# A change to a kernel

A Trainium2 kernel in raw Bass. Each change is traced through the code before it is run; then its result is given, and at the end why.

## The inputs

From the reference program:

~~~python
kernel_name = 'mk_xattn_ffn_d1_seqx_r4_c6ec25'
~~~

The reference program's inputs, by name, type and shape:

~~~text
x: float32 [16, 128, 256]
ctx_1024: float32 [16, 128, 256]
L0_xattn_wqg: float32 [256]
L0_xattn_bqg: float32 [256]
L0_xattn_wkg: float32 [256]
L0_xattn_bkg: float32 [256]
L0_xattn_wvg: float32 [256]
L0_xattn_bvg: float32 [256]
L0_xattn_wql: float32 [256]
L0_xattn_bql: float32 [256]
L0_xattn_wkl: float32 [256]
L0_xattn_bkl: float32 [256]
L0_xattn_wvl: float32 [256]
L0_xattn_bvl: float32 [256]
L0_xattn_wp: float32 [256]
L0_xattn_bp: float32 [256]
L0_ffn_gate_w: float32 [256, 8]
L0_ffn_w1: float32 [8, 256, 1024]
L0_ffn_b1: float32 [8, 1024]
L0_ffn_w2: float32 [8, 1024, 256]
L0_ffn_b2: float32 [8, 256]
~~~

## The kernel

This version passes the check below. Parts that the changes do not touch are left out, as marked.

~~~python
from contextlib import ExitStack
import concourse.bass as bass
from concourse import mybir
ALU = mybir.AluOpType
ACT = mybir.ActivationFunctionType
AX = mybir.AxisListType
F32 = mybir.dt.float32
I32 = mybir.dt.int32
BF16 = mybir.dt.bfloat16
F16 = mybir.dt.float16
P = 128
EPS = 1e-5
BIG = 3.0e38
PARAMS = 20
def after(eng, sem, value):
    if value > 0:
        eng.wait_ge(sem, value)
def xattn_moe_kernel(nc, x, ctx_in, ctx_t, q_rows, ck, vcol, bias9, gate, w1, b1x, w2, out):
    T, _, D = x.shape
    E = w1.shape[0]
    C = D // P
    F = w1.shape[2] // C
    FC = F // P
    NH = 4
    HD = D // NH
    TOKENS = T * P
    NB = 2 * TOKENS // P + E - 1
    ROWS = TOKENS + P
    SCALE = float(D) ** -0.5
    XSCALE = 256.0
    WSCALE = 2.0 ** 14
    NV = 4
    xn_dram = nc.dram_tensor("xn_rows", (ROWS, D + E), F32, kind="Internal").ap()
    with ExitStack() as ctx:
        def sb(name, shape, dt=F32):
            return ctx.enter_context(nc.sbuf_tensor(name, shape, dt))
        def sem(name):
            return ctx.enter_context(nc.semaphore(name))
        PIECE = 1024
        HALF = 2 * PIECE
        SLOT = 4 * PIECE
        SPARE = E
        W = sb("W", [P, E + 1, SLOT])
# ... lines 44 to 47 left out
        wsq = sb("wsq", [P, 3 * E])
# ... lines 49 to 55 left out
        EXPP = sb("EXPP", [P, E, PARAMS])
        slot_par = sb("slot_par", [P, E + 1, PARAMS])
        XP = sb("XP", [P, 3, PARAMS])
        XR = sb("XR", [P, 2 * HALF])
        X = XR[:, 0:T * D].rearrange("p (t d) -> p t d", t=T)
        XS = XR[:, :].rearrange("p (n x) -> p n x", n=2)
        XW = [XS[:, n, :].bitcast(F16).rearrange("p (c r f) -> p c r f", c=C, r=2) for n in range(2)]
        def carver(whole):
            used = [0]
            def piece(*shape):
                n = 1
                for s in shape:
                    n *= s
                a = whole[:, used[0]:used[0] + n]
                used[0] += n
                names = "abcd"[:len(shape)]
                return a.rearrange(f"p ({' '.join(names)}) -> p {' '.join(names)}", **dict(zip(names, shape)))
            return piece
# ... lines 74 to 77 left out
        CX = early(NV, D)
# ... lines 79 to 81 left out
        GROUP = 8
# ... lines 83 to 85 left out
        KW = att(2, D)
        KB = att(2, D)
# ... lines 88 to 92 left out
        vT = att(NV, NH, P)
# ... lines 94 to 109 left out
        XG = rout(3, D + E)
        XT = rout(2 * C * P)[:, :].bitcast(F16).rearrange("p (n r c t) -> p n r c t", n=2, r=2, c=C)
# ... lines 112 to 114 left out
        Y = rout(2, D)
        iotaBX = shared[:, 6400:6400 + NB * T].bitcast(F16).rearrange("p (b t) -> p b t", b=NB)
# ... lines 117 to 119 left out
        V = late(NB * T)[:, :].bitcast(F16).rearrange("p (b t) -> p b t", b=NB)
# ... lines 121 to 123 left out
        ones32 = sb("ones32", [P, P])
# ... lines 125 to 128 left out
        GW = sb("GW", [P, C, E])
        vcols = sb("vcols", [P, 2 * NH + C])
        half = sb("half", [P, 1])
# ... lines 132 to 137 left out
        rs2 = sb("rs2", [P, 2, 2])
# ... lines 139 to 172 left out
        ps = [ctx.enter_context(nc.psum_tensor(f"bank{n}", [P, 512], F32)) for n in range(8)]
        pS = [ps[n][:, 0:4 * HD].rearrange("p (c g e) -> p c g e", c=C, g=2) for n in range(2)]
        ex = [ps[n][:, 4 * HD:8 * HD].rearrange("p (a e) -> p a e", e=HD) for n in range(2)]
        QW = ps[2][:, :].rearrange("p (g d) -> p g d", g=2)
        QB = ps[3][:, :].rearrange("p (g d) -> p g d", g=2)
        pAT = ps[4][:, 0:D].rearrange("p (c d) -> p c d", c=C)
        pO = ps[5][:, 0:D]
        pL = ps[6][:, 0:T * E].rearrange("p (t e) -> p t e", e=E)
        pXT = ps[6][:, 2 * P:2 * P + D].rearrange("p (c n) -> p c n", c=C)
        pBack = ps[5][:, 0:T * E]
        pCount = ps[5][:, T * E:2 * T * E]
        pGram = ps[7][:, :].rearrange("p (e f) -> p e f", f=P)
        pGram2 = [ps[n][:, 0:P] for n in range(3)]
        pSum = ps[7][:, 0:3 * E]
        pTok = ps[4][:, 0:NB]
        pHT = [[ps[2 * n + m][:, :].rearrange("p (c n) -> p c n", n=P) for m in range(2)] for n in range(2)]
        pY = [ps[4][:, 0:D], ps[5][:, 0:D]]
        pGT = ps[6][:, 0:D].rearrange("p (c n) -> p c n", c=C)
        x_in = [sem(f"x_in{n}") for n in range(5)]
        c_in = [sem(f"c_in{n}") for n in range(NV)]
        vt_in = [sem(f"vt_in{n}") for n in range(NV)]
        rows_in, v_in, g_in, b1_in, bias_in = (sem("rows_in"), sem("v_in"), sem("g_in"), sem("b1_in"), sem("bias_in"))
        w_in = [sem(f"w_in{n}") for n in range(4)]
# ... lines 196 to 200 left out
        x1_out = sem("x1_out")
        filled, made, eye_step = sem("filled"), sem("made"), sem("eye_step")
        spread, wp_ok = sem("spread"), sem("wp_ok")
        kw_in, kb_in = sem("kw_in"), sem("kb_in")
        b1sq_ok, gram_ok, trace_ok = sem("b1sq_ok"), sem("gram_ok"), sem("trace_ok")
        gram2_ok, trace2_ok = sem("gram2_ok"), sem("trace2_ok")
        wsum_mm, scale_step, scale1_ok = sem("wsum_mm"), sem("scale_step"), sem("scale1_ok")
        wsum2_mm, scale2_step, scale2_ok = sem("wsum2_mm"), sem("scale2_step"), sem("scale2_ok")
        st1a, st1, rs1a, rs1_ok = sem("st1a"), sem("st1"), sem("rs1a"), sem("rs1_ok")
        st2a, st2, rs2a, rs2b, rs2_ok = sem("st2a"), sem("st2"), sem("rs2a"), sem("rs2b"), sem("rs2_ok")
        var_last, inv_last = sem("var_last"), sem("inv_last")
        qmul, q_ok, kmul, k_ok = sem("qmul"), sem("q_ok"), sem("kmul"), sem("k_ok")
        s_ok, max_ok, exp_ok, inv_ok, pr_ok = sem("s_ok"), sem("max_ok"), sem("exp_ok"), sem("inv_ok"), sem("pr_ok")
        vt_ok, at_ok, as_ok, o_ok, x1_ok = sem("vt_ok"), sem("at_ok"), sem("as_ok"), sem("o_ok"), sem("x1_ok")
        xn_ok, xt_ok, xts_ok, l_ok = sem("xn_ok"), sem("xt_ok"), sem("xts_ok"), sem("l_ok")
        route = sem("route")
        gap_ok, gate_exp, mask_ok, rank_ok = sem("gap_ok"), sem("gate_exp"), sem("mask_ok"), sem("rank_ok")
# ... lines 218 to 227 left out
        waited_sp, waited_act = sem("waited_sp"), sem("waited_act")
        FIRST, LAST = -2, T + 4
        CONVERTED = 4 * E
        MADE = 10
        FETCH = (0, 1, 2, 4, 5, 6, 8, 9, 10, 12, 13, 14, 15, 16, 17, 18)
        PRODUCT = (3, 4, 5, 7, 8, 9, 11, 12)
        SUMS1 = 14
        def rs1_calls(t):
            return 1 if t == 0 else 2 + t // 4
        def piece(slot, n, part=None):
            at = n * PIECE
            if part is None:
                return W[:, slot, at:at + PIECE]
            return Wh[:, slot, 2 * at + part * PIECE:2 * at + (part + 1) * PIECE]
        def whole(a):
            return a.rearrange("p a x -> p (a x)")
        def params_of(b):
            return slot_par[:, SPARE, :] if b < 4 else XP[:, b % 3, :]
        def par_uses(b):
            return (b - 4) // 3 + 1
        block = ctx.enter_context(nc.Block())
        @block.sync
        def _(sp):
            def load_x(a, b, n):
                sp.dma_start(X[:, a:b, :], x[a:b].rearrange("t p d -> p t d")).then_inc(x_in[n], 16)
            def load_ctx(t):
                sp.dma_start(CX[:, t % NV, :], ctx_in[t]).then_inc(c_in[t % NV], 16)
            def load_vt(t):
                sp.dma_start(vT[:, t % NV].rearrange("p h n -> p (h n)"), ctx_t[t]).then_inc(vt_in[t % NV], 16)
            load_x(0, 1, 0)
            load_ctx(0)
# ... lines 259 to 323 left out
        def _(pool):
            pool.dma_start(vcols[:, :], vcol).then_inc(v_in, 16)
            pool.dma_start(GW[:, :, :].rearrange("p c e -> p (c e)"), gate).then_inc(g_in, 16)
            pool.dma_start(EXPP[:, :, :], b1x).then_inc(b1_in, 16)
            pool.wait_ge(filled, 11)
            pool.affine_select(out=ident[:, :], in_=ident[:, :], compare_op=ALU.not_equal, fill=1.0, base=0,
                               pattern=[[-1, P]], channel_multiplier=1).then_inc(made, 1)
            pool.affine_select(out=notri[:, :], in_=notri[:, :], compare_op=ALU.is_ge, fill=-1.0, base=-1,
                               pattern=[[1, P]], channel_multiplier=-1).then_inc(made, 1)
            pool.iota(iotaE[:, :], pattern=[[1, E]], base=-E, channel_multiplier=0,
                      allow_small_or_imprecise_dtypes=True).then_inc(made, 1)
            pool.iota(iota8[:, :], pattern=[[1, E]], base=0, channel_multiplier=0,
                      allow_small_or_imprecise_dtypes=True).then_inc(made, 1)
            pool.iota(slotno[:, :], pattern=[[0, 1]], base=0, channel_multiplier=1,
                      allow_small_or_imprecise_dtypes=True).then_inc(made, 1)
            pool.iota(tokid[:, :, :], pattern=[[0, 2], [P, T]], base=-TOKENS, channel_multiplier=1,
                      allow_small_or_imprecise_dtypes=True).then_inc(made, 1)
            def attention(i):
                t = i - 2
                if 0 <= t < T - 2:
                    n = t % 2
                    var, mean, inv, nmr = mv2[:, n, 1:2], mv2[:, n, 0:1], rs2[:, n, 0:1], rs2[:, n, 1:2]
                    pool.wait_ge(st2, t + 1)
                    after(pool, xn_ok, t - 1)
                    pool.tensor_tensor(inv, var, eps[:, :], ALU.add).then_inc(rs2a, 1)
                    pool.wait_ge(rs2a, t + 1)
                    pool.tensor_tensor(inv, inv, half[:, :], ALU.pow).then_inc(rs2b, 1)
                    pool.wait_ge(rs2b, t + 1)
                    pool.tensor_scalar(nmr, mean, inv, -1.0, ALU.mult, ALU.mult).then_inc(rs2_ok, 1)
                t = i + 2
                for t in (0, 1) if i == FIRST else (t,) if 1 < t < T else ():
                    pool.wait_ge(c_in[t % NV], 16 * (t // NV + 1))
                    if t == 0:
                        factors(0, 1)
                        pool.wait_ge(kw_in, 16)
                    after(pool, s_ok, t - 1)
                    c = CX[:, t % NV, :].rearrange("p (o d) -> p o d", o=1).broadcast_to([P, 2, D])
                    pool.tensor_tensor(k[:, t % 2], c, KW, ALU.mult).then_inc(kmul, 1)
                    if t == 0:
                        pool.wait_ge(kb_in, 16)
                    pool.wait_ge(kmul, t + 1)
                    pool.tensor_tensor(k[:, t % 2], k[:, t % 2], KB, ALU.add).then_inc(k_ok, 1)
                for at, a, b in ((-2, 1, 4), (1, 4, 8), (5, 8, 12), (9, 12, 16)):
                    if i == at:
                        factors(a, b)
            calls = [0]
            def factors(a, b):
                calls[0] += 1
                inv = rs1[:, a:b]
                pool.wait_ge(st1, b)
                pool.tensor_tensor(inv, mv1[:, a:b, 1:2].rearrange("p t o -> p (t o)"),
                                   eps[:, :].broadcast_to([P, b - a]), ALU.add).then_inc(rs1a, 1)
                pool.wait_ge(rs1a, calls[0])
                pool.tensor_tensor(inv, inv, half[:, :].broadcast_to([P, b - a]), ALU.pow).then_inc(rs1_ok, 1)
            for i in range(FIRST, T):
                attention(i)
            pool.iota(iotaB128[:, :], pattern=[[P, NB]], base=0, channel_multiplier=0,
                      allow_small_or_imprecise_dtypes=True).then_inc(made, 1)
            pool.iota(eyeE[:, :, :], pattern=[[1, E], [-1, E]], base=0, channel_multiplier=0,
                      allow_small_or_imprecise_dtypes=True).then_inc(eye_step, 1)
            pool.wait_ge(eye_step, 1)
            pool.tensor_scalar(eyeE[:, :, :], eyeE[:, :, :], 0.0, None, ALU.is_equal).then_inc(made, 1)
            pool.wait_ge(bias_placed, 16 * 3)
            pool.iota(iotaR, pattern=[[1, P], [0, GROUP]], base=0, channel_multiplier=0,
                      allow_small_or_imprecise_dtypes=True).then_inc(made, 1)
            for t in range(T - 2, T):
                pool.wait_ge(var_last, t - T + 3)
                pool.tensor_tensor(rs2[:, t % 2, 0:1], rs2[:, t % 2, 0:1], half[:, :], ALU.pow).then_inc(inv_last, 1)
                if t == T - 2:
                    pool.iota(iotaBX, pattern=[[1, NB], [0, 2 * T]], base=0, channel_multiplier=0,
                              allow_small_or_imprecise_dtypes=True).then_inc(made, 1)
            pool.wait_ge(mask_ok, 1)
            pool.wait_ge(gate_exp, 1)
            pool.tensor_tensor(tmpB, mk[1], ew.rearrange("p (t o) -> p t o", o=1).broadcast_to([P, T, E]), ALU.mult)\
                .then_inc(comb_step, 1)
            pool.wait_ge(comb_step, 1)
            pool.tensor_tensor(tmpB, tmpB, mk[0], ALU.add).then_inc(comb_step, 1)
            pool.wait_ge(comb_step, 2)
            pool.wait_ge(den_ok, 2)
# ... lines 403 to 410 left out
            for i in range(-2, NB + 2):
# ... lines 412 to 419 left out
                if 0 <= b:
                    after(pool, added, 16 * b)
                    pool.wait_ge(ys_ok, b + 1)
                    pool.indirect_dma_start(out=out,
                                            out_offset=bass.IndirectOffsetOnAxis(ap=row_of[:, b:b + 1], axis=0),
                                            in_=Y[:, b % 2, :], in_offset=None, compute_op=ALU.add,
                                            bounds_check=ROWS - 1, oob_is_err=True).then_inc(added, 16)
        @block.scalar
        def _(act):
# ... lines 429 to 431 left out
            act.wait_ge(v_in, 16)
            act.activation(vcols[:, 2 * NH:], vcols[:, 2 * NH:], ACT.Copy, scale=2.0).then_inc(wp_ok, 1)
            def normalised(t):
                if 0 <= t < T - 2:
                    act.wait_ge(rs2_ok, t + 1)
                    after(act, xn_out[t % NV], 16 * (t // NV))
                    after(act, xt_ok, t - NV + 1)
                    act.activation(xn[:, t % NV, :], X[:, t, :], ACT.Identity, bias=rs2[:, t % 2, 1:2],
                                   scale=rs2[:, t % 2, 0:1]).then_inc(xn_ok, 1)
            def transposed(t):
                if 0 <= t < T:
                    act.wait_ge(xt_ok, t + 1)
                    after(act, l_ok, t)
                    act.activation(xnT, pXT, ACT.Copy).then_inc(xts_ok, 1)
            def copied(t):
                if 0 <= t < T:
                    act.wait_ge(at_ok, t + 1)
                    after(act, o_ok, t)
                    act.activation(aT, pAT, ACT.Copy).then_inc(as_ok, 1)
            def exponentials(t):
                if 0 <= t < T:
                    n = t % 2
                    act.wait_ge(max_ok, t + 1)
                    for a in range(4):
                        act.activation(ex[n][:, a, :], pS[n][:, a // 2, a % 2, :], ACT.Exp, bias=nmax[:, n, a:a + 1],
                                       accum_out=rsum[:, n, a:a + 1]).then_inc(exp_ok, 1)
            def values(t):
                if 0 <= t < T:
                    act.wait_ge(vt_in[t % NV], 16 * (t // NV + 1))
                    for h in range(NH):
                        act.activation(vT[:, t % NV, h, :], vT[:, t % NV, h, :], ACT.Identity,
                                       bias=vcols[:, NH + h:NH + h + 1], scale=vcols[:, h:h + 1]).then_inc(vt_ok, 1)
            for i in range(FIRST, T - 2):
                copied(i - 1)
                exponentials(i)
                normalised(i - 2)
                transposed(i - 3)
                values(i + 1)
            copied(T - 3)
            exponentials(T - 2)
            exponentials(T - 1)
            normalised(T - 4)
            transposed(T - 5)
            copied(T - 2)
            values(T - 1)
            copied(T - 1)
            transposed(T - 4)
            normalised(T - 3)
            transposed(T - 3)
            transposed(T - 2)
            def square_sums(e):
                act.wait_ge(gram2_ok, e + 1)
                act.activation(pGram2[e % 3], pGram2[e % 3], ACT.Relu, accum_out=wsq[:, 2 * E + e:2 * E + e + 1])\
                   .then_inc(trace2_ok, 1)
            def high(n, src, dst, scales):
                act.activation(whole(piece(dst, n, 0)), whole(piece(src, n)), ACT.Copy,
                               scale=scales).then_inc(high_ok, 1)
            def params(src, dst):
                act.activation(slot_par[:, dst, :], EXPP[:, src, :], ACT.Copy).then_inc(param_ok, 1)
            def biases(src, dst):
                act.activation(B2s[0:3, dst, :], B2[0:3, src, :], ACT.Copy, scale=y_scale[0:3, src]).then_inc(b2_ok, 1)
            square_sums(0)
            transposed(T - 1)
            for e in range(1, 4):
                square_sums(e)
            act.wait_ge(gap_ok, 1)
            act.activation(ew, sel, ACT.Exp).then_inc(gate_exp, 1)
            act.wait_ge(gate_exp, 1)
            act.activation(idle[:, :], sel[:, 0:1], ACT.Gelu).then_inc(gelu_set, 1)
            for e in range(4, E):
                square_sums(e)
            act.wait_ge(comb_ok, 1)
            act.dma_start(xn_dram[0:TOKENS, D:D + E].rearrange("(t p) e -> p t e", p=P), comb).then_inc(comb_out, 16)
            act.wait_ge(scale1_ok, 3)
            act.wait_ge(perm_ok, 1)
            act.wait_ge(bias_placed, 16 * 3)
            act.wait_ge(bias_zero, 3)
            for n in range(NV):
                act.wait_ge(xn_out[n], 16 * (T // NV))
            held = {"src": bass.ds(act.value_load(perm[0:1, 1:2], min_val=0, max_val=E - 1), 1)}
            spare_slot = slice(SPARE, SPARE + 1)
            for n in range(2):
                high(n, held["src"], spare_slot, wscale[:, 0, held["src"]])
            act.wait_ge(scale2_ok, 3)
            act.wait_ge(ohr_ok, 2 * T // GROUP)
            params(held["src"], spare_slot)
            for n in range(2, 4):
                high(n, held["src"], spare_slot, wscale[:, 1, held["src"]])
            for i in range(-1, NB + 1):
                b = i + 1
# ... lines 522 to 559 left out
        def _(dve):
            def col(a):
                return a.rearrange("p (e o) -> p e o", o=1).broadcast_to([P, E, E])
            def stats(t):
                dve.bn_stats(st6[:, 0, t % 2, :], X[:, t, :]).then_inc(st1a, 1)
            def aggregate(t):
                dve.wait_ge(st1a, t + 1)
                dve.bn_aggr(mv1[:, t, :], st6[:, 0, t % 2, :]).then_inc(st1, 1)
            def traces(r):
                dve.wait_ge(gram_ok, 4 * (r + 1))
                dve.tensor_reduce(wsq[:, 4 * r:4 * r + 4], pGram, AX.X, ALU.max).then_inc(trace_ok, 1)
            dve.memset(ones32[:, :], 1.0).then_inc(filled, 1)
            dve.memset(scale_row, SCALE).then_inc(filled, 1)
            dve.memset(half[:, :], -0.5).then_inc(filled, 1)
            dve.memset(eps[:, :], EPS).then_inc(filled, 1)
            dve.memset(pr, 0.0).then_inc(filled, 1)
# ... lines 576 to 596 left out
            def power_of(cols, step, first):
                bits = wpow2[:, cols]
                dve.tensor_scalar(bits, wsum[:, cols].bitcast(I32), 0x7F800000, 1, ALU.bitwise_and, ALU.arith_shift_right)\
                   .then_inc(step, 1)
                dve.wait_ge(step, first + 1)
                dve.tensor_scalar(bits, bits, -1.0, float(0x5F000000), ALU.mult, ALU.add).then_inc(step, 1)
                dve.wait_ge(step, first + 2)
                dve.tensor_scalar(bits, bits, 0x7F800000, None, ALU.bitwise_and).then_inc(step, 1)
                dve.wait_ge(step, first + 3)
                dve.tensor_scalar(winv[:, cols], bits, -1.0, float(0x7F000000), ALU.mult, ALU.add).then_inc(step, 1)
            up, down = wpow2[:, :].bitcast(F32), winv[:, :].bitcast(F32)
            def scales_of_first():
                dve.wait_ge(wsum_mm, 1)
                dve.tensor_scalar(wsum[:, 0:2 * E], pSum[:, 0:2 * E], 1e-30, None, ALU.max).then_inc(scale_step, 1)
                dve.wait_ge(scale_step, 1)
                dve.scalar_tensor_tensor(out=wsum[:, E:2 * E], in0=wsum[:, 0:E], scalar=float(D), in1=wsum[:, E:2 * E],
                                         op0=ALU.mult, op1=ALU.add).then_inc(scale_step, 1)
                dve.wait_ge(scale_step, 2)
                power_of(slice(0, 2 * E), scale_step, 2)
                dve.tensor_scalar(wscale[:, 0, :], up[:, 0:E], WSCALE, None, ALU.mult).then_inc(scale1_ok, 1)
                dve.tensor_scalar(EXPP[:, :, HSC], up[:, E:2 * E], WSCALE, None, ALU.mult).then_inc(scale1_ok, 1)
                dve.wait_ge(scale_step, 6)
                dve.tensor_scalar(EXPP[:, :, HUN], down[:, 0:E], 1.0 / (WSCALE * XSCALE), None, ALU.mult)\
                   .then_inc(scale1_ok, 1)
            def scales_of_second():
                dve.wait_ge(wsum2_mm, 1)
                dve.tensor_scalar(wsum[:, 2 * E:], pSum[:, 2 * E:], 1e-30, None, ALU.max).then_inc(scale2_step, 1)
                dve.wait_ge(scale2_step, 1)
                power_of(slice(2 * E, 3 * E), scale2_step, 1)
                dve.tensor_scalar(wscale[:, 1, :], up[:, 2 * E:], WSCALE, None, ALU.mult).then_inc(scale2_ok, 1)
                dve.scalar_tensor_tensor(out=y_scale[:, :], in0=up[:, 2 * E:], scalar=WSCALE * WSCALE,
                                         in1=up[:, E:2 * E], op0=ALU.mult, op1=ALU.mult).then_inc(scale2_ok, 1)
                dve.wait_ge(scale2_step, 5)
                dve.scalar_tensor_tensor(out=y_unscale[:, :], in0=down[:, 2 * E:], scalar=1.0 / (WSCALE * WSCALE),
                                         in1=down[:, E:2 * E], op0=ALU.mult, op1=ALU.mult).then_inc(scale2_step, 1)
                dve.wait_ge(scale2_step, 6)
                dve.tensor_tensor(EXPP[:, :, PICK:PICK + E], eyeE[:, :, :], col(y_unscale[:, :]), ALU.mult)\
                   .then_inc(scale2_ok, 1)
            def scaled_q(tq):
                dve.wait_ge(spread, 1)
                after(dve, q_ok, tq)
                dve.scalar_tensor_tensor(out=qu, in0=X[:, tq:tq + 1, :].broadcast_to([P, 2, D]),
                                         scalar=mv1[:, tq, 0:1], in1=QW,
                                         op0=ALU.subtract, op1=ALU.mult).then_inc(qmul, 1)
            def affine_q(tq):
                after(dve, s_ok, tq - 1)
                dve.wait_ge(qmul, tq + 1)
                dve.wait_ge(rs1_ok, rs1_calls(tq))
                dve.wait_ge(spread, 2)
                dve.scalar_tensor_tensor(out=q[:, tq % 2], in0=qu, scalar=rs1[:, tq:tq + 1],
                                         in1=QB, op0=ALU.mult, op1=ALU.add).then_inc(q_ok, 1)
            def largest(t):
                n = t % 2
                dve.wait_ge(s_ok, t + 1)
                after(dve, exp_ok, 4 * (t - 1))
                dve.tensor_reduce(nmax[:, n, :], pS[n].rearrange("p c g e -> p (c g) e"), AX.X, ALU.max,
                                  negate=True).then_inc(max_ok, 1)
            scaled_q(0)
            affine_q(0)
# ... lines 656 to 660 left out
            largest(0)
            def normalised(t):
                dve.wait_ge(inv_last, t - T + 3)
                dve.wait_ge(xn_ok, t)
                dve.wait_ge(xn_out[t % NV], 16 * (t // NV))
                dve.wait_ge(xt_ok, t - NV + 1)
                dve.scalar_tensor_tensor(out=xn[:, t % NV, :], in0=X[:, t, :], scalar=mv2[:, t % 2, 0:1],
                                         in1=rs2[:, t % 2, 0:1].broadcast_to([P, D]),
                                         op0=ALU.subtract, op1=ALU.mult).then_inc(xn_ok, 1)
            for i in range(FIRST, T + 1):
# ... lines 671 to 688 left out
                if i == 3:
                    dve.wait_ge(b1_in, 16)
                    dve.tensor_tensor(b1sq[:, :, :], EXPP[:, :, 0:FC], EXPP[:, :, 0:FC], ALU.mult).then_inc(b1sq_ok, 1)
                    dve.wait_ge(b1sq_ok, 1)
                    dve.tensor_reduce(wsq[:, E:2 * E], b1sq[:, :, :], AX.X, ALU.add).then_inc(b1sq_ok, 1)
                if 0 <= t < T:
                    dve.wait_ge(exp_ok, 4 * (t + 1))
# ... lines 696 to 700 left out
                    for c in range(C):
                        dve.scalar_tensor_tensor(out=pr[:, n, 2 * c:2 * c + 2, :], in0=ex[n][:, 2 * c:2 * c + 2, :],
                                                 scalar=vcols[:, 2 * NH + c:2 * NH + c + 1],
                                                 in1=rinv[:, n, 2 * c:2 * c + 2].rearrange("p (a o) -> p a o", o=1)
                                                 .broadcast_to([P, 2, HD]),
                                                 op0=ALU.mult, op1=ALU.mult).then_inc(pr_ok, 1)
                t, n = i - 1, (i - 1) % 2
                if i == T:
                    normalised(T - 2)
                if 0 <= t < T:
                    dve.wait_ge(o_ok, t + 1)
                    dve.tensor_tensor(X[:, t, :], pO, X[:, t, :], ALU.add).then_inc(x1_ok, 1)
                    dve.wait_ge(x1_ok, t + 1)
                    after(dve, st2, t - 1)
                    dve.bn_stats(st6[:, 1, t % 2, :], X[:, t, :]).then_inc(st2a, 1)
                    dve.wait_ge(st2a, t + 1)
                    after(dve, xn_ok, t - 1)
                    after(dve, rs2_ok, min(t - 1, T - 2))
                    dve.bn_aggr(mv2[:, t % 2, :], st6[:, 1, t % 2, :]).then_inc(st2, 1)
                    if t >= T - 2:
                        dve.wait_ge(st2, t + 1)
                        dve.tensor_tensor(rs2[:, n, 0:1], mv2[:, n, 1:2], eps[:, :], ALU.add).then_inc(var_last, 1)
            normalised(T - 1)
            scales_of_first()
            steps = [0]
            def chain(ins):
                ins.then_inc(route, 1)
                steps[0] += 1
                dve.wait_ge(route, steps[0])
            def beside(ins):
                ins.then_inc(route, 1)
                steps[0] += 1
            def row(a):
                return a.rearrange("p (o e) -> p o e", o=1).broadcast_to([P, E, E])
            def two_best(logits, a, b):
                def over(v):
                    return v.rearrange("p (t o) -> p t o", o=1).broadcast_to([P, b - a, E])
                number = iotaE[:, :].rearrange("p (o e) -> p o e", o=1).broadcast_to([P, b - a, E])
                hit, rest = tmpA[:, a:b, :], tmpB[:, a:b, :]
                for n in range(2):
# ... lines 741 to 746 left out
                    if n == 0:
                        chain(dve.scalar_tensor_tensor(out=rest, in0=mark, scalar=-BIG, in1=logits,
                                                       op0=ALU.mult, op1=ALU.add))
                        logits = rest
            dve.wait_ge(made, 6)
            dve.wait_ge(l_ok, T)
            two_best(pL, 0, T)
            dve.tensor_tensor(chosen[:, :].rearrange("p (t e) -> p t e", e=E), mk[0], mk[1], ALU.add).then_inc(mask_ok, 1)
            dve.tensor_tensor(sel, m12[:, 1, :], m12[:, 0, :], ALU.subtract).then_inc(gap_ok, 1)
            dve.wait_ge(rank_ok, 1)
# ... lines 757 to 761 left out
            dve.wait_ge(gate_exp, 1)
            dve.tensor_scalar(den, ew, 1.0, None, ALU.add).then_inc(den_ok, 1)
            chain(dve.tensor_scalar(cnt_blk[:, :], cnt_i[:, :], -P, None, ALU.bitwise_and))
            dve.wait_ge(den_ok, 1)
# ... lines 766 to 790 left out
            for n in range(NV):
                dve.wait_ge(xn_out[n], 16 * (T // NV))
            dve.wait_ge(made, MADE)
            chain(dve.tensor_tensor(ohB, iotaBX, blk_h[:, :].rearrange("p (o t) -> p o t", o=1)
                                    .broadcast_to([P, NB, N2]), ALU.is_equal))
# ... lines 796 to 802 left out
            chain(dve.tensor_scalar(tv[:, :], pTok, 0.0, slotno[:, 0:1], ALU.is_ge, ALU.mult))
            dve.scalar_tensor_tensor(out=row_of[:, :], in0=pTok, scalar=float(TOKENS), in1=tv[:, :],
                                     op0=ALU.add, op1=ALU.add).then_inc(tok_ok, 1)
            def low(n, src, dst, scales):
                dve.scalar_tensor_tensor(out=whole(piece(dst, n, 1)), in0=whole(piece(src, n)), scalar=scales,
                                         in1=whole(piece(dst, n, 0)), op0=ALU.mult, op1=ALU.subtract).then_inc(low_ok, 1)
            scales_of_second()
            held = {"src": bass.ds(dve.value_load(perm[0:1, 1:2], min_val=0, max_val=E - 1), 1)}
            spare_slot = slice(SPARE, SPARE + 1)
            for n in range(2):
                dve.wait_ge(high_ok, n + 1)
                low(n, held["src"], spare_slot, wscale[:, 0, held["src"]])
            def slots_of_blocks():
                def by_rank(a):
                    return a.rearrange("p (o j) -> p o j", o=1).broadcast_to([P, NB, E - 1])
                chain(dve.tensor_tensor(ends[:, :], offs[:, :], cnt_blk[:, :], ALU.add))
                beside(dve.tensor_tensor(eqm, eqr, row(ends[:, :]), ALU.mult))
                chain(dve.tensor_tensor(step_e[:, 0:E - 1], permf[:, 1:E], permf[:, 0:E - 1], ALU.subtract))
                chain(dve.tensor_reduce(endr[:, :], eqm, AX.X, ALU.add))
                chain(dve.tensor_tensor(crossed, iotaB128[:, :].rearrange("p (b o) -> p b o", o=1).broadcast_to([P, NB, E - 1]),
                                        by_rank(endr[:, 0:E - 1]), ALU.is_ge))
                chain(dve.tensor_tensor(crossed, crossed, by_rank(step_e[:, 0:E - 1]), ALU.mult))
                chain(dve.tensor_reduce(slot_of[:, :], crossed, AX.X, ALU.add))
                dve.tensor_scalar(wslot[:, :], slot_of[:, :], float(SPARE), None, ALU.add).then_inc(wslot_ok, 1)
            for i in range(-1, NB + 1):
                b = i + 1
# ... lines 829 to 842 left out
                if 0 <= b < NB:
# ... lines 844 to 846 left out
                    for m in range(2):
# ... lines 848 to 852 left out
                        dve.scalar_tensor_tensor(out=hb[:, part, :], in0=pHT[n][m],
                                                 scalar=par[:, HUN:HUN + 1],
                                                 in1=par[:, 4 * m:4 * m + 4].rearrange("p (c o) -> p c o", o=1)
                                                 .broadcast_to([P, 4, P]),
                                                 op0=ALU.mult, op1=ALU.add).then_inc(hb_ok, 1)
                        if m == 0:
                            dve.wait_ge(xg_ok[b % 3], 16 * (b // 3 + 1))
# ... lines 860 to 867 left out
                    dve.wait_ge(pick_ok, b + 1)
                    dve.tensor_reduce(w_of[:, b:b + 1], picks[:, n, :], AX.X, ALU.add).then_inc(got_w, 1)
                    for m in range(2):
                        part = slice(4 * m, 4 * m + 4)
# ... lines 872 to 878 left out
        def _(pe):
            def squares(to, w):
                pe.wait_ge(w_in[w % 4], 16 * (w // 4 + 1))
                for j in range(2 * PIECE // P):
                    at = (w // E) * HALF + j * P
                    cols = Wtop[:, w % E, at:at + P, 1:2].rearrange("p x o -> p (x o)")
                    mm = pe.matmul(to, cols, cols, start=(j == 0), stop=(j == 2 * PIECE // P - 1))
                return mm
            def keep_busy(to, n):
                for _ in range(n):
                    pe.matmul(to, ones[:, :], ones[:, :], start=True, stop=True)
            def squares_of_second(e):
                after(pe, trace2_ok, e - 2)
                squares(pGram2[e % 3], E + e).then_inc(gram2_ok, 1)
            def scores(t):
                if 0 <= t < T:
                    n = t % 2
                    pe.wait_ge(q_ok, t + 1)
                    pe.wait_ge(k_ok, t + 1)
                    after(pe, pr_ok, 2 * (t - 1))
                    for c in range(C):
                        for g in range(2):
                            for h in range(2):
                                ch = slice(c * P + h * HD, c * P + (h + 1) * HD)
                                mm = pe.matmul(pS[n][h * HD:(h + 1) * HD, c, g, :], q[:, n, g, ch], k[:, n, g, ch],
                                               start=True, stop=True)
                    mm.then_inc(s_ok, 1)
            def weights_turned(t):
                if 0 <= t < T:
                    pe.wait_ge(pr_ok, 2 * (t + 1))
                    after(pe, as_ok, t)
                    for c in range(C):
                        mm = pe.transpose(pAT[:, c, :], pr[:, t % 2, 2 * c:2 * c + 2, :].rearrange("p g e -> p (g e)"),
                                          ident[:, :])
                    mm.then_inc(at_ok, 1)
            def attended(t):
                if 0 <= t < T:
                    pe.wait_ge(as_ok, t + 1)
                    pe.wait_ge(vt_ok, 4 * (t + 1))
                    after(pe, x1_ok, t)
                    if t == 0:
                        pe.wait_ge(bias_placed, 16 * 3)
                    pe.matmul(pO, ones3[:, :], B2[:, E, :], start=True, stop=False)
                    for h in range(NH):
                        mm = pe.matmul(pO[:, h * HD:(h + 1) * HD], vT[:, t % NV, h, :],
                                       aT[:, h // 2, (h % 2) * HD:(h % 2 + 1) * HD], start=False, stop=(h == NH - 1))
                    mm.then_inc(o_ok, 1)
            def rows_turned(t):
                if 0 <= t < T:
                    pe.wait_ge(xn_ok, t + 1)
                    after(pe, xts_ok, t)
                    for c in range(C):
                        mm = pe.transpose(pXT[:, c, :], xn[:, t % NV, c * P:(c + 1) * P], ident[:, :])
                    mm.then_inc(xt_ok, 1)
            def logits_of(t):
                if 0 <= t < T:
                    pe.wait_ge(xts_ok, t + 1)
                    if t == 0:
                        pe.wait_ge(g_in, 16)
                    for c in range(C):
                        mm = pe.matmul(pL[:, t, :], xnT[:, c, :], GW[:, c, :], start=(c == 0), stop=(c == C - 1))
                    mm.then_inc(l_ok, 1)
            pe.wait_ge(filled, 2)
            pe.wait_ge(rows_in, 16)
            for n in range(2):
                pe.matmul(ps[2 + n][:, :], scale_row, rows[:, 2 * n * D:(2 * n + 2) * D], start=True, stop=True)\
                  .then_inc(spread, 1)
            pe.wait_ge(made, 1)
            pe.wait_ge(filled, 8)
            keep_busy(pAT[:, 0, :], 26)
            for i in range(FIRST, T - 1):
                scores(i + 1)
                if i < 0:
                    keep_busy(pAT[:, 0, :], 16)
                rows_turned(i - 3)
                attended(i - 1)
                if i in PRODUCT:
                    w = PRODUCT.index(i)
                    after(pe, trace_ok, w // 4)
                    squares(pGram[:, w % 4, :], w).then_inc(gram_ok, 1)
                elif 0 <= i < SUMS1:
                    keep_busy(pAT[:, 0, :], 18)
                elif i == SUMS1:
                    pe.wait_ge(trace_ok, 2)
                    pe.wait_ge(b1sq_ok, 2)
                    pe.matmul(pSum[:, 0:2 * E], ones32[:, :], wsq[:, 0:2 * E], start=True, stop=True).then_inc(wsum_mm, 1)
                    keep_busy(pAT[:, 0, :], 12)
                logits_of(i - 3)
                weights_turned(i)
            rows_turned(T - 4)
            attended(T - 2)
            weights_turned(T - 1)
            keep_busy(pGram2[2], 6)
            logits_of(T - 4)
            rows_turned(T - 3)
            attended(T - 1)
            squares_of_second(0)
            logits_of(T - 3)
            rows_turned(T - 2)
            keep_busy(pGram2[2], 6)
            logits_of(T - 2)
            squares_of_second(1)
            rows_turned(T - 1)
            keep_busy(pGram2[2], 6)
            logits_of(T - 1)
            for e in range(2, 4):
                squares_of_second(e)
            pe.wait_ge(made, 6)
            pe.wait_ge(mask_ok, 1)
            by_expert = chosen[:, :].rearrange("p (t e) -> p e t", e=E)
            pe.matmul(pBack, notri[:, :], by_expert, start=True, stop=True)
            pe.matmul(pCount, ones[:, :], by_expert, start=True, stop=True).then_inc(rank_ok, 1)
            for e in range(4, E):
                squares_of_second(e)
            pe.wait_ge(trace2_ok, E)
            pe.matmul(pSum[:, 2 * E:], ones32[:, :], wsq[:, 2 * E:], start=True, stop=True).then_inc(wsum2_mm, 1)
            keep_busy(pGram2[0], 16)
            pe.wait_ge(v_ok, 1)
            for t in range(2 * T):
                if t % GROUP == 0:
                    pe.wait_ge(ohr_ok, t // GROUP + 1)
                pe.matmul(pTok, ohR[:, t // GROUP, :, t % GROUP], V[:, :, t], start=(t == 0), stop=(t == 2 * T - 1))\
                  .then_inc(table_mm, 1)
            keep_busy(pGram2[0], 40)
            for i in range(-1, NB + 1):
                b = i + 1
                if b < NB:
                    pe.wait_ge(xg_ok[b % 3], 16 * (b // 3 + 1))
                    after(pe, gts_ok, b)
                    for c in range(C):
                        mm = pe.transpose(pGT[:, c, :], XG[:, b % 3, c * P:(c + 1) * P], ident[:, :])
                    mm.then_inc(gt_ok, 1)
                    if b == 0:
                        keep_busy(pGram2[0], 12)
                b = i - 1
                if 0 <= b < 4:
                    slot = slice(SPARE, SPARE + 1)
                elif b >= 4:
                    if b == 4:
                        pe.wait_ge(wslot_ok, 1)
# ... lines 1019 to 1039 left out
                if 0 <= b:
# ... lines 1041 to 1051 left out
                    pe.matmul(pY[n], ones3[:, :], B2s[:, slot, :].rearrange("p a d -> p (a d)"),
                              start=False, stop=True).then_inc(y_ok, 1)
def kernel(**inputs):
    import numpy as _np
# ... lines 1056 to 1060 left out
    T, N, D = x.shape
# ... lines 1062 to 1065 left out
    E, _, F = w1.shape
    def by_head(a, b):
        return _np.concatenate([a.reshape(4, D // 4).T, b.reshape(4, D // 4).T], axis=0)
# ... lines 1069 to 1071 left out
    laid = {
# ... lines 1073 to 1076 left out
        "ck": _np.tile(_np.concatenate([att[s] for s in ("wkg", "wkl", "bkg", "bkl")])[None, :], (N, 1)),
# ... lines 1078 to 1087 left out
    for name, a in laid.items():
        a = _np.ascontiguousarray(a)
        arrays[f"in_{name}"] = a
        args.append(nc.dram_tensor(f"in_{name}", a.shape, _mybir.dt.from_np(a.dtype), kind="ExternalInput").ap())
    args.append(nc.dram_tensor("out_0", (T * N + N, D), _mybir.dt.float32, kind="ExternalOutput").ap())
# ... lines 1093 to 1096 left out
~~~

## The check

Each version is built for the chip and then run in the instruction-level simulator with its race detector on. The run must end, and the outputs must be finite and agree with the reference within bounds. A version can fail by a data race, a semaphore race, a deadlock, NaN or inf, wrong values, a read of memory that it has not written, or a refusal by the build. The simulator fills memory that was never written with NaN and refuses most reads of bytes that still belong to an earlier tile.

## Change 1, to the kernel above

~~~diff
--- before.py
+++ after.py
@@ -208,7 +208,7 @@
         wsum2_mm, scale2_step, scale2_ok = sem("wsum2_mm"), sem("scale2_step"), sem("scale2_ok")
         st1a, st1, rs1a, rs1_ok = sem("st1a"), sem("st1"), sem("rs1a"), sem("rs1_ok")
         st2a, st2, rs2a, rs2b, rs2_ok = sem("st2a"), sem("st2"), sem("rs2a"), sem("rs2b"), sem("rs2_ok")
-        var_last, inv_last = sem("var_last"), sem("inv_last")
+        var_last, inv_last, vt_last = sem("var_last"), sem("inv_last"), sem("vt_last")
         qmul, q_ok, kmul, k_ok = sem("qmul"), sem("q_ok"), sem("kmul"), sem("k_ok")
         s_ok, max_ok, exp_ok, inv_ok, pr_ok = sem("s_ok"), sem("max_ok"), sem("exp_ok"), sem("inv_ok"), sem("pr_ok")
         vt_ok, at_ok, as_ok, o_ok, x1_ok = sem("vt_ok"), sem("at_ok"), sem("as_ok"), sem("o_ok"), sem("x1_ok")
@@ -375,23 +375,27 @@
                                    eps[:, :].broadcast_to([P, b - a]), ALU.add).then_inc(rs1a, 1)
                 pool.wait_ge(rs1a, calls[0])
                 pool.tensor_tensor(inv, inv, half[:, :].broadcast_to([P, b - a]), ALU.pow).then_inc(rs1_ok, 1)
-            for i in range(FIRST, T):
+            for i in range(FIRST, T - 1):
                 attention(i)
+            pool.wait_ge(vt_in[(T - 1) % NV], 16 * ((T - 1) // NV + 1))
+            for h in range(NH):
+                pool.tensor_scalar(vT[:, (T - 1) % NV, h, :], vT[:, (T - 1) % NV, h, :], vcols[:, h:h + 1],
+                                   vcols[:, NH + h:NH + h + 1], ALU.mult, ALU.add).then_inc(vt_last, 1)
+            attention(T - 1)
             pool.iota(iotaB128[:, :], pattern=[[P, NB]], base=0, channel_multiplier=0,
                       allow_small_or_imprecise_dtypes=True).then_inc(made, 1)
             pool.iota(eyeE[:, :, :], pattern=[[1, E], [-1, E]], base=0, channel_multiplier=0,
                       allow_small_or_imprecise_dtypes=True).then_inc(eye_step, 1)
             pool.wait_ge(eye_step, 1)
             pool.tensor_scalar(eyeE[:, :, :], eyeE[:, :, :], 0.0, None, ALU.is_equal).then_inc(made, 1)
+            for t in range(T - 2, T):
+                pool.wait_ge(var_last, t - T + 3)
+                pool.tensor_tensor(rs2[:, t % 2, 0:1], rs2[:, t % 2, 0:1], half[:, :], ALU.pow).then_inc(inv_last, 1)
             pool.wait_ge(bias_placed, 16 * 3)
             pool.iota(iotaR, pattern=[[1, P], [0, GROUP]], base=0, channel_multiplier=0,
                       allow_small_or_imprecise_dtypes=True).then_inc(made, 1)
-            for t in range(T - 2, T):
-                pool.wait_ge(var_last, t - T + 3)
-                pool.tensor_tensor(rs2[:, t % 2, 0:1], rs2[:, t % 2, 0:1], half[:, :], ALU.pow).then_inc(inv_last, 1)
-                if t == T - 2:
-                    pool.iota(iotaBX, pattern=[[1, NB], [0, 2 * T]], base=0, channel_multiplier=0,
-                              allow_small_or_imprecise_dtypes=True).then_inc(made, 1)
+            pool.iota(iotaBX, pattern=[[1, NB], [0, 2 * T]], base=0, channel_multiplier=0,
+                      allow_small_or_imprecise_dtypes=True).then_inc(made, 1)
             pool.wait_ge(mask_ok, 1)
             pool.wait_ge(gate_exp, 1)
             pool.tensor_tensor(tmpB, mk[1], ew.rearrange("p (t o) -> p t o", o=1).broadcast_to([P, T, E]), ALU.mult)\
@@ -470,10 +474,9 @@
             copied(T - 3)
             exponentials(T - 2)
             exponentials(T - 1)
+            copied(T - 2)
             normalised(T - 4)
             transposed(T - 5)
-            copied(T - 2)
-            values(T - 1)
             copied(T - 1)
             transposed(T - 4)
             normalised(T - 3)
@@ -498,7 +501,7 @@
             act.activation(ew, sel, ACT.Exp).then_inc(gate_exp, 1)
             act.wait_ge(gate_exp, 1)
             act.activation(idle[:, :], sel[:, 0:1], ACT.Gelu).then_inc(gelu_set, 1)
-            for e in range(4, E):
+            for e in range(4, E - 2):
                 square_sums(e)
             act.wait_ge(comb_ok, 1)
             act.dma_start(xn_dram[0:TOKENS, D:D + E].rearrange("(t p) e -> p t e", p=P), comb).then_inc(comb_out, 16)
@@ -512,6 +515,8 @@
             spare_slot = slice(SPARE, SPARE + 1)
             for n in range(2):
                 high(n, held["src"], spare_slot, wscale[:, 0, held["src"]])
+            for e in range(E - 2, E):
+                square_sums(e)
             act.wait_ge(scale2_ok, 3)
             act.wait_ge(ohr_ok, 2 * T // GROUP)
             params(held["src"], spare_slot)
@@ -705,8 +710,6 @@
                                                  .broadcast_to([P, 2, HD]),
                                                  op0=ALU.mult, op1=ALU.mult).then_inc(pr_ok, 1)
                 t, n = i - 1, (i - 1) % 2
-                if i == T:
-                    normalised(T - 2)
                 if 0 <= t < T:
                     dve.wait_ge(o_ok, t + 1)
                     dve.tensor_tensor(X[:, t, :], pO, X[:, t, :], ALU.add).then_inc(x1_ok, 1)
@@ -720,6 +723,7 @@
                     if t >= T - 2:
                         dve.wait_ge(st2, t + 1)
                         dve.tensor_tensor(rs2[:, n, 0:1], mv2[:, n, 1:2], eps[:, :], ALU.add).then_inc(var_last, 1)
+            normalised(T - 2)
             normalised(T - 1)
             scales_of_first()
             steps = [0]
@@ -806,12 +810,12 @@
             def low(n, src, dst, scales):
                 dve.scalar_tensor_tensor(out=whole(piece(dst, n, 1)), in0=whole(piece(src, n)), scalar=scales,
                                          in1=whole(piece(dst, n, 0)), op0=ALU.mult, op1=ALU.subtract).then_inc(low_ok, 1)
-            scales_of_second()
             held = {"src": bass.ds(dve.value_load(perm[0:1, 1:2], min_val=0, max_val=E - 1), 1)}
             spare_slot = slice(SPARE, SPARE + 1)
             for n in range(2):
                 dve.wait_ge(high_ok, n + 1)
                 low(n, held["src"], spare_slot, wscale[:, 0, held["src"]])
+            scales_of_second()
             def slots_of_blocks():
                 def by_rank(a):
                     return a.rearrange("p (o j) -> p o j", o=1).broadcast_to([P, NB, E - 1])
@@ -914,7 +918,10 @@
             def attended(t):
                 if 0 <= t < T:
                     pe.wait_ge(as_ok, t + 1)
-                    pe.wait_ge(vt_ok, 4 * (t + 1))
+                    if t < T - 1:
+                        pe.wait_ge(vt_ok, 4 * (t + 1))
+                    else:
+                        pe.wait_ge(vt_last, 4)
                     after(pe, x1_ok, t)
                     if t == 0:
                         pe.wait_ge(bias_placed, 16 * 3)
@@ -946,7 +953,7 @@
             pe.wait_ge(made, 1)
             pe.wait_ge(filled, 8)
             keep_busy(pAT[:, 0, :], 26)
-            for i in range(FIRST, T - 1):
+            for i in range(FIRST, T - 2):
                 scores(i + 1)
                 if i < 0:
                     keep_busy(pAT[:, 0, :], 16)
@@ -956,50 +963,57 @@
                     w = PRODUCT.index(i)
                     after(pe, trace_ok, w // 4)
                     squares(pGram[:, w % 4, :], w).then_inc(gram_ok, 1)
-                elif 0 <= i < SUMS1:
+                elif i >= 0:
                     keep_busy(pAT[:, 0, :], 18)
-                elif i == SUMS1:
-                    pe.wait_ge(trace_ok, 2)
-                    pe.wait_ge(b1sq_ok, 2)
-                    pe.matmul(pSum[:, 0:2 * E], ones32[:, :], wsq[:, 0:2 * E], start=True, stop=True).then_inc(wsum_mm, 1)
-                    keep_busy(pAT[:, 0, :], 12)
                 logits_of(i - 3)
                 weights_turned(i)
+            scores(T - 1)
+            rows_turned(T - 5)
+            attended(T - 3)
+            pe.wait_ge(trace_ok, 2)
+            pe.wait_ge(b1sq_ok, 2)
+            pe.matmul(pSum[:, 0:2 * E], ones32[:, :], wsq[:, 0:2 * E], start=True, stop=True).then_inc(wsum_mm, 1)
+            keep_busy(pGram2[2], 12)
+            weights_turned(T - 2)
+            keep_busy(pGram2[2], 8)
+            attended(T - 2)
+            logits_of(T - 5)
             rows_turned(T - 4)
-            attended(T - 2)
+            keep_busy(pGram2[2], 6)
             weights_turned(T - 1)
+            logits_of(T - 4)
             keep_busy(pGram2[2], 6)
-            logits_of(T - 4)
+            attended(T - 1)
             rows_turned(T - 3)
-            attended(T - 1)
-            squares_of_second(0)
+            keep_busy(pGram2[2], 14)
             logits_of(T - 3)
             rows_turned(T - 2)
-            keep_busy(pGram2[2], 6)
+            keep_busy(pGram2[2], 8)
             logits_of(T - 2)
-            squares_of_second(1)
             rows_turned(T - 1)
-            keep_busy(pGram2[2], 6)
+            keep_busy(pGram2[2], 8)
             logits_of(T - 1)
-            for e in range(2, 4):
+            for e in range(4):
                 squares_of_second(e)
             pe.wait_ge(made, 6)
             pe.wait_ge(mask_ok, 1)
             by_expert = chosen[:, :].rearrange("p (t e) -> p e t", e=E)
             pe.matmul(pBack, notri[:, :], by_expert, start=True, stop=True)
             pe.matmul(pCount, ones[:, :], by_expert, start=True, stop=True).then_inc(rank_ok, 1)
-            for e in range(4, E):
+            for e in range(4, E - 2):
                 squares_of_second(e)
-            pe.wait_ge(trace2_ok, E)
-            pe.matmul(pSum[:, 2 * E:], ones32[:, :], wsq[:, 2 * E:], start=True, stop=True).then_inc(wsum2_mm, 1)
-            keep_busy(pGram2[0], 16)
+            keep_busy(pGram2[0], 36)
             pe.wait_ge(v_ok, 1)
             for t in range(2 * T):
                 if t % GROUP == 0:
                     pe.wait_ge(ohr_ok, t // GROUP + 1)
                 pe.matmul(pTok, ohR[:, t // GROUP, :, t % GROUP], V[:, :, t], start=(t == 0), stop=(t == 2 * T - 1))\
                   .then_inc(table_mm, 1)
-            keep_busy(pGram2[0], 40)
+            for e in range(E - 2, E):
+                squares_of_second(e)
+            pe.wait_ge(trace2_ok, E)
+            pe.matmul(pSum[:, 2 * E:], ones32[:, :], wsq[:, 2 * E:], start=True, stop=True).then_inc(wsum2_mm, 1)
+            keep_busy(pGram2[2], 12)
             for i in range(-1, NB + 1):
                 b = i + 1
                 if b < NB:
@@ -1009,7 +1023,7 @@
                         mm = pe.transpose(pGT[:, c, :], XG[:, b % 3, c * P:(c + 1) * P], ident[:, :])
                     mm.then_inc(gt_ok, 1)
                     if b == 0:
-                        keep_busy(pGram2[0], 12)
+                        keep_busy(pGram2[2], 12)
                 b = i - 1
                 if 0 <= b < 4:
                     slot = slice(SPARE, SPARE + 1)
~~~

### Trace

1. Hunks in order.
   - A new semaphore `vt_last`.
   - Pool: `attention` stops at T-2. Four `tensor_scalar` on `vT` slot (T-1)%NV follow, then `attention(T-1)`. The `inv_last` powers precede `iotaR` and `iotaBX`.
   - ACT: `copied(T - 2)` moves up and `values(T - 1)` goes. `square_sums` 4..E-3 keep their place, and E-2, E-1 move behind `high` 0 and 1.
   - DVE: `normalised(T - 2)` moves behind the loop, and `scales_of_second()` moves behind the two `low` calls.
   - PE: `attended(T-1)` waits on `vt_last`. The tail is unrolled, with dummies in `pGram2[2]` (bank 2). Squares E-2, E-1 and the second `pSum` matmul (bank 7) follow the table matmuls. `keep_busy(pGram2[0], 36)` (bank 0) now precedes the `trace2_ok` wait for E.

2. Sizes. `SUMS1 = 14` was the last index of `range(FIRST, T - 1)`, so T=16. `FETCH` has 16 entries for the 2E weight halves, and `traces` covers four columns at a time, so E=8. NB = 32 + 7 = 39. No SBUF or PSUM tensor is added.

3. Does Pool read `vcols` before its DMA lands? Pool issues that load but has no wait on `v_in`. At i=14, `attention` waits `st2` 13. That follows `o_ok` 13, whose matmuls waited on `vt_ok`, and ACT incremented `vt_ok` after `act.wait_ge(v_in, 16)`. The bytes are therefore ordered. ACT rescales only columns `2 * NH:`, while Pool reads 0..7. Both scalars are fp32 [P,1] and everything is in SBUF, so the operands suit GpSimd.

4. Is `vT` slot 3 safe for t=15? Pool waits `vt_in[3]` at 16*(3+1)=64, and each head is scaled once. ACT's loop ends at i=13 with `values(14)`, so nobody scales slot 3 a second time. `attended(15)` waits `vt_last` 4, which counts all four writes. The SP lines that load the slot are left out and unchanged.

5. Pool order and `made`. The late increments remain iotaB128, eyeE, iotaR, iotaBX, giving the total `MADE = 10`. `iotaBX` used to follow `var_last` 1 and now follows `var_last` 2, which is a stronger order. `var_last` comes from DVE at i=15 and 16; these do not wait on the iotas, so no cycle forms there.

6. Does the tail of PE, ACT and DVE lock up?
   - `scores(15)` needs `pr_ok` 28.
   - `rows_turned(11)` needs `xn_ok` 12 from ACT's i=13.
   - `attended(13)` needs `as_ok` 14, and `copied(13)` precedes the exponentials of 14.
   - `weights_turned(14)` needs `pr_ok` 30, then ACT reaches `copied(14)` after `exponentials(15)`, fed by `scores(15)` already issued.
   - `logits_of(11)` needs `transposed(11)`, which follows `normalised(12)`; that needs `rs2_ok` 13, from Pool's i=14.
   - `weights_turned(15)` precedes `logits_of(12)` on PE. ACT needs the former for `copied(15)` before `transposed(12)`, so the order fits.
   - `rows_turned(13)` needs `rs2_ok` 14 from `attention(15)`, which needs `st2` 14 and `xn_ok` 12. `vt_last` sits before it and needs only a DMA.

   This chain advances.

7. `normalised(14)` after the DVE loop: could `bn_aggr` of 15 wait for it? `after(dve, xn_ok, t - 1)` at t=15 asks for 14, and ACT's rows 0..13 give 14. The slots `mv2[:, 0]` and `rs2[:, 0]` for row 14 are not rewritten by row 15, which uses slot 1. No cycle, and no clobber.

8. Dummies in bank 2 in the tail: `QW` lives there. They follow `scores(15)`, which waited `q_ok` 16, and `affine_q` had waited `qmul` 16, so the last read of `QW` is done. Square 2 comes later on the same PE queue. Bank 6 (`pXT` and `pL`) alternates `rows_turned(t)` and `logits_of(t)`, and the latter waits `xts_ok` t+1, so ACT's read of `pXT` has ended before PE writes the bank again. Bank 4 gets no dummies after the loop.

9. Squares at the end of routing. `squares_of_second(e)` waits `trace2_ok` e-2, since the bank's former user is e-3.
   - e=3 writes `pGram2[0]` after trace 0 (count 1).
   - e=4 writes `pGram2[1]` after count 2.
   - e=5 writes `pGram2[2]` after count 3, so traces 0, 1 and 2 are done.
   - Then `keep_busy(pGram2[0], 36)` writes bank 0, columns 0..127. Its former user is e=3, whose trace is count 4.

10. What does ACT do to bank 0 for e=3? `act.activation(pGram2[e % 3], pGram2[e % 3], ACT.Relu, accum_out=...)` reads and writes the same 128 columns, then increments to 4. Does another wait give PE that count? `mask_ok` comes from DVE after `l_ok` 16, which reaches back to `transposed(15)`. In ACT's program that stands after `square_sums(0)` and before `square_sums(1)`, so it does not cover 3. `made` 6 comes from Pool's opening. `w_in` for half 13 counts a weight load; the SP lines are left out, but its printed count is no trace of e=3. The `v_ok` wait stands after the dummies. The old code had `pe.wait_ge(trace2_ok, E)` directly before its `keep_busy(pGram2[0], 16)`, and that wait moved behind the table.

11. Consequence. PE writes bank 0 while ACT's read and write of the same bytes may still be outstanding, and no printed line orders them. The Trainium skill's PSUM page says a TensorE write and a ScalarE access to one bank × quadrant at once raise a collision. The routing on DVE likely leaves ACT ample time, but that is duration, not a semaphore edge.

12. Remaining places. Square 6 waits count 4 and square 7 count 5. ACT reaches them after `high` 0 and 1, which need `scale1_ok`, `perm_ok` and other earlier work, not `wsum2_mm`. DVE's two `low` calls need those highs, and `scales_of_second` then gets `wsum2_mm`. No cycle shows. The later dummies in `pGram2[2]` follow the wait for `trace2_ok` 8. `two_best` and `kernel` are partly left out, and the change does not touch them.

13. Weighing. Values and progress appear intact. The one open access is the 36 dummies in bank 0 against `square_sums(3)`, ordered only up to count 3 where 4 is needed. It exists whatever the timing for a detector that follows semaphores, so a data race is the forecast. If the detector judged only real overlap, the version might pass.

Verdict before the run: it fails with a data race (chance of passing: 11 in 100).

### Result

The version deadlocked.

~~~text
DeadlockException: Deadlock detected!
simulate(): machine quiescent with 54 timeline(s) still parked — deadlock:
  core 0 I-216: parked on SemWait { wait: SyncWait { sync_type: semaphore, id: 194, ant_name: Some("wslot_ok"), wait_mode: sem_ge_imm, wait_value: Some(1), wait_reg: None }, receive_overhead_ns: 0 }
  core 0 I-2186: parked on SemWait { wait: SyncWait { sync_type: semaphore, id: 187, ant_name: Some("mask_ok"), wait_mode: sem_ge_imm, wait_value: Some(1), wait_reg: None }, receive_overhead_ns: 8 }
  core 0 I-2886: parked on SemWait { wait: SyncWait { sync_type: semaphore, id: 146, ant_name: Some("gram2_ok"), wait_mode: sem_ge_imm, wait_value: Some(1), wait_reg: None }, receive_overhead_ns: 8 }
  core 0 I-4955: parked on SemWait { wait: SyncWait { sync_type: semaphore, id: 183, ant_name: Some("l_ok"), wait_mode: sem_ge_imm, wait_value: Some(16), wait_reg: None }, receive_overhead_ns: 7 }
[cut]
~~~

## Trying a fix

The message is cut; PE's own wait is not in it. `gram2_ok` at least 1 is the wait of `square_sums(0)` on ACT, `l_ok` 16 that of DVE before `two_best`, and `mask_ok` 1 follows from DVE. The change moved `squares_of_second(0)` on PE behind `logits_of(T - 1)`. That call waits for `xts_ok` 16, from `transposed(T - 1)`, which ACT still issues behind `square_sums(0)`. Each engine thus waits for the other; step 10 read this order but missed the cycle. A repair must let `transposed(T - 1)` precede the first square sum. Reordering ACT keeps PE's new tail, whereas moving the square back would undo part of it. The unrun open access of steps 9 to 11 also needs `trace2_ok` 4 before the 36 dummies.

~~~diff
--- before.py
+++ after.py
@@ -494,7 +494,6 @@
             def biases(src, dst):
                 act.activation(B2s[0:3, dst, :], B2[0:3, src, :], ACT.Copy, scale=y_scale[0:3, src]).then_inc(b2_ok, 1)
-            square_sums(0)
             transposed(T - 1)
-            for e in range(1, 4):
+            for e in range(4):
                 square_sums(e)
             act.wait_ge(gap_ok, 1)
@@ -1003,4 +1002,5 @@
             for e in range(4, E - 2):
                 squares_of_second(e)
+            pe.wait_ge(trace2_ok, 4)
             keep_busy(pGram2[0], 36)
             pe.wait_ge(v_ok, 1)
~~~

`transposed(15)` now needs only `rows_turned(15)` and `l_ok` 15, both earlier on PE, so `xts_ok` reaches 16 and the squares follow. The new wait for `trace2_ok` 4 needs only squares 0 to 3, already issued, and ACT's sums 0 to 3 precede its `gap_ok` wait, so it adds no cycle. The risk is a second fault in left-out lines, such as a semaphore count on SP or an overlapping buffer; the printed order of the rest appears sound. Chance of passing: 83 in 100.

The patched version passed the check.

The run confirms the two edits together: the cycle is gone and nothing behind it fails; it was not run on a chip. The wait for `trace2_ok` 4 was not tested alone, so the race that it closes is argued from the waits, not shown. Its count is what bank 0 needs, no more. It gives up the overlap of PE's 36 dummies with `square_sums(3)`; the change's moves on PE stay. The try's "A repair must let `transposed(T - 1)` precede the first square sum" is too strong: issuing `squares_of_second(0)` on PE before `logits_of(T - 1)`, as the first kernel did, breaks the cycle too.

## Why change 1 failed

The deciding rule is in the code: each engine meets its waits in program order, and here each of two waits needs an increment that the other engine issues later. In the first kernel `squares_of_second(0)` stood before `logits_of(T - 3)`, so ACT's order was harmless. A chip would hang as well: the Trainium skill's page on debugging hangs names an unsatisfiable set of semaphore waits as a usual cause.

The trace in hindsight. Step 6 stopped at `rows_turned(13)` and declared "This chain advances" without running the last trips, down to `logits_of(15)`. Step 12's "No cycle shows" holds for the late squares and scales that it looks at, but it did not return to the tail. Step 10 used ACT's order only to judge bank 0 and never asked what raises `gram2_ok` to 1, although the diff printed both the removal of `squares_of_second(0)` from the middle of the tail and its new place in `for e in range(4)`. Its "directly before" also passes over the second `pSum` matmul, which stood between the old wait and its dummies; the order that it draws from them is right.

The second fault, `keep_busy(pGram2[0], 36)` against `square_sums(3)`, holds by the printed waits: count 3 is reached where 4 is needed. No run showed it, since the deadlock comes earlier on every schedule and the patched version closes both at once. Step 13's "Values and progress appear intact" is false as to progress, and it forecast this race although the certain cycle precedes it.

To carry over. When work is moved later on one engine, find the waits on its increments in the other engines' programs. Check that nothing the moved work now stands behind needs an instruction that follows such a wait, down to the last trip of the unrolled tail.
